# Two-stage graph attention, feed-forward layer and layer normalisations over batched graphs

A Trainium2 kernel in raw Bass, and a series of changes to it. Each change is traced through the code, then its result is given.

The kernel runs edge attention and then node attention as 2 * S steps, one head pair of a four-graph group per step, and follows them with a feed-forward layer of K hidden chunks per group. Weights and activations are split into a high and a low part, and each projection is built from passes over these parts into PSUM. The sync queue issues the loads and stores, the PE multiplies and transposes, the scalar engine makes the high parts of inputs and weights, biases and exponentials, the vector engine makes the low parts, `e_hi`, masks and normalisations, and the pool engine computes inverse deviations. Each queue runs its own program with a short prologue, a loop over pairs of groups and a tail. Counting semaphores such as `w_lo_done`, `exp_done`, `h_used` and `y_mm` are the only order between the queues, and many buffers have two slots.

## The inputs

The reference program's inputs, by name, type and shape:

~~~text
x: float32 [64, 128, 512]
adj: float32 [64, 128, 128]
L0_gnn_n2e_q_w: float32 [512, 512]
L0_gnn_n2e_q_b: float32 [512]
L0_gnn_n2e_k_w: float32 [512, 512]
L0_gnn_n2e_k_b: float32 [512]
L0_gnn_n2e_v_w: float32 [512, 512]
L0_gnn_n2e_v_b: float32 [512]
L0_gnn_e2n_q_w: float32 [512, 512]
L0_gnn_e2n_q_b: float32 [512]
L0_gnn_e2n_k_w: float32 [512, 512]
L0_gnn_e2n_k_b: float32 [512]
L0_gnn_e2n_v_w: float32 [512, 512]
L0_gnn_e2n_v_b: float32 [512]
L0_gnn_norm1_g: float32 [512]
L0_gnn_norm1_b: float32 [512]
L0_gnn_norm2_g: float32 [512]
L0_gnn_norm2_b: float32 [512]
L0_gnn_norm3_g: float32 [512]
L0_gnn_norm3_b: float32 [512]
L0_gnn_ffn_w1: float32 [2048, 512]
L0_gnn_ffn_b1: float32 [2048]
L0_gnn_ffn_w2: float32 [512, 2048]
L0_gnn_ffn_b2: float32 [512]
~~~

## The kernel

This version passes the check below. Parts that the changes do not touch are left out, as marked.

~~~python
from contextlib import ExitStack
import concourse.bass as bass
from concourse import mybir
F32 = mybir.dt.float32
F32R = mybir.dt.float32r
ALU = mybir.AluOpType
ACT = mybir.ActivationFunctionType
AX_X = mybir.AxisListType.X
P = 128
GB = 4
GT = GB * P
HD = 64
PAIR = 2 * HD
EPS = 1e-5
MASKED = -1.0e30
def wait(engine, sem, value):
    if isinstance(value, int) and value <= 0:
        return
    engine.wait_ge(sem, value)
def over_pairs(engine, per_pair, n, body):
    body(0)
    with engine.Fori(1, n // per_pair - 1) as i:
        body(i * per_pair)
    body(n - per_pair)
def gnn_kernel(nc, a, out):
    NB, N, D = a["x"].shape
    edgesT = nc.dram_tensor("edgesT_scratch", [NB, D, N], F32, kind="Internal").ap()
    nodes = nc.dram_tensor("nodes_scratch", [NB, N, D], F32, kind="Internal").ap()
# ... lines 29 to 39 left out
    C = D // P
    S = NB // GB * C
    ALL = 2 * S
    assert C == GB and D == GT and S % (2 * C) == 0 and S >= 6 * C
    SCALE = float(HD) ** -0.5
    EDGES, NODES = 0, 1
    H = dram["w1"].shape[1]
    K = H // P
    U = NB // GB * K
# ... lines 49 to 51 left out
    with ExitStack() as ctx:
        def sb(label, shape, dt=F32):
            return ctx.enter_context(nc.sbuf_tensor(f"att_{label}", shape, dt))
        def ps(label, shape):
            return ctx.enter_context(nc.psum_tensor(f"att_{label}", shape, F32))
        def sem(label):
            return ctx.enter_context(nc.semaphore(f"att_{label}"))
        def tile(label, dt=F32R):
            return sb(label, [P, 4, 512], dt)[:]
        def both_types(label, shape=(P, 4, 512)):
            with nc.sbuf_tensor(f"att_{label}_f32", list(shape), F32) as place:
                as_f32 = place[:]
            return as_f32, sb(f"{label}_f32r", list(shape), F32R)[:]
# ... lines 65 to 127 left out
        CONSTS = 5 * 16
# ... lines 129 to 163 left out
        def live(i):
            return not isinstance(i, int) or 0 <= i < ALL
        def attention_of(i, ph):
            if isinstance(i, int):
                return NODES if i >= S else EDGES
            return ph
        def slot_count(i, parity):
            return (i - parity) * 8 + 16
# ... lines 172 to 180 left out
        def node_weights_in(s):
            short_steps = (1, 2, 3, 5, 6, 7)
            if isinstance(s, int) and s in short_steps:
                first = 3 * C + 2 * short_steps.index(s)
                return first, first + 1
            return ()
        def first_edge_chunks(s):
            if isinstance(s, int) and s == S - 3:
                return 0, 1
            if isinstance(s, int) and s == S - 2:
                return 2, 3
            return ()
        def live_unit(u):
            return not isinstance(u, int) or 0 <= u < U
        rest = sorted([(k, ("w2", k)) for k in range(K)] + [(i // C * C - 1, ("w1", i)) for i in range(C, NW1)])
        need, rest = rest, [piece for _, piece in rest]
        in_unit = [rest[:4], rest[4:6], rest[6:7], rest[7:8]] + [rest[n:n + 4] for n in range(8, len(rest), 4)]
        assert all(at_most >= k for k, unit in enumerate(in_unit) for at_most, piece in sorted(need) if piece in unit)
        order = [("w1", i) for i in range(C)] + rest
        at = {piece: n for n, piece in enumerate(order)}
        def piece_of(tiles, piece):
            kind, i = piece
            if kind == "w1":
                return tiles[i // C][:, i % C]
            return tiles[i // 4][:, i % 4]
        def group_slot(b):
            return slice(b * P, (b + 1) * P)
        w1_beside = {ALL - 4: (0, 1), ALL - 3: (2, 3)}
        nodes_beside = {ALL - 4: (0,), ALL - 3: (1,), ALL - 2: (2, 3)}
        def beside(plan, s):
            return plan.get(s, ()) if isinstance(s, int) else ()
        KEEP = 10
        def kept(u):
            return isinstance(u, int) and u >= U - K + KEEP
        def hidden_parts(u, k):
            if kept(u) and k >= KEEP + 2:
                return n_hi[0][:, k - KEEP - 2], n_lo[0][:, k - KEEP - 2]
            return h_hi[:, k % 2], h_lo[:, k % 2]
        def tail_bank(t):
            if isinstance(t, int) and t > ALL - GB:
                return ps_t[(t - ALL + GB - 1) % 2]
            return ps_tok
        block = ctx.enter_context(nc.Block())
        @block.sync
        def _(sp):
            def load_x(n, c, group_start, ph):
                wait(sp, x_lo_done, n - 1)
                graph = group_start - S * attention_of(group_start, ph)
                sp.dma_start(x_raw[:, c % 2].rearrange("f (b n) -> f b n", b=GB), dram["xT"][bass.ds(graph, GB), c * P:(c + 1) * P, :]
                             .rearrange("b f n -> f b n")).then_inc(x_in[c % 2], 16)
            def load_e(n, c, group_start):
# ... lines 232 to 235 left out
                if isinstance(n, int) and n == 0:
                    sp.wait_ge(w_lo_done, 6 * C)
                wait(sp, e_full_done, n - 1)
                sp.dma_start(e_raw[:, c % 2].rearrange("f (b n) -> f b n", b=GB),
                             dram["edgesT"][bass.ds(group_start, GB), c * P:(c + 1) * P, :]
                             .rearrange("b f n -> f b n")).then_inc(e_in[c % 2], 16)
            def load_adj(group_start, par, ph):
                att = attention_of(group_start, ph)
                graph = group_start - S * att
                sp.dma_start(mask[:, par].rearrange("i (b j) -> i b j", b=GB),
                             dram["adj" if att else "adjT"][bass.ds(graph, GB)]
                             .rearrange("b i j -> i b j")).then_inc(adj_in, 16)
            def load_w(i):
                wait(sp, w_lo_done, i - 3)
                sp.dma_start(w_raw[:, i % 4], dram["w"][i // (3 * C)]["qkv"[i // C % 3]]
                             [(i % C) * P:(i % C + 1) * P, :]).then_inc(w_in[i % 4], 16)
            def load_nodes(t0, par):
                for b in range(GB):
                    sp.dma_start(rows[par][:, b], dram["nodes"][t0 + b]).then_inc(nodes_in[par], 16)
            def load_ffw(n):
                kind, i = order[n]
                src = (dram["w1"][(i % C) * P:(i % C + 1) * P, (i // C) * D:(i // C + 1) * D] if kind == "w1"
                       else dram["w2"][i * P:(i + 1) * P, :])
                wait(sp, ffw_lo_done, n - 3)
                sp.dma_start(w_stage[:, n % 4], src).then_inc(ffw_in[n % 4], 16)
            for c in range(2):
                load_x(c, c, 0, EDGES)
                load_w(c)
            load_w(2)
            load_w(3)
            for c in range(2, C):
                load_x(c, c, 0, EDGES)
            for att in (EDGES, NODES):
                sp.dma_start(q_bias[:, att], dram["q_b"][att]).then_inc(biases_in, 16)
                sp.dma_start(k_bias[:, att], dram["k_b"][att]).then_inc(biases_in, 16)
            for i in range(C, 3 * C):
                load_w(i)
                if i == 2 * C - 1:
                    load_adj(0, 0, EDGES)
                    sp.dma_start(ident[:], dram["ident"]).then_inc(consts_in, 16)
            sp.dma_start(gain[:], dram["gain"]).then_inc(consts_in, 16)
            sp.dma_start(shift[:], dram["shift"]).then_inc(consts_in, 16)
            for att in (EDGES, NODES):
                sp.dma_start(v_bias[:, att], dram["v_b"][att].partition_broadcast(P)).then_inc(consts_in, 16)
            load_x(4, 0, GB, EDGES)
            load_x(5, 1, GB, EDGES)
            for i in range(3 * C, 3 * C + 4):
                load_w(i)
            def step(s, m, par, ph):
                t = s - 5
                group = s - m
                if live(t + 1):
                    wait(sp, summed, t)
                    slot = (m - 4) % 2
                    graph = t + 1 - S * attention_of(t + 1, ph)
                    sp.dma_start(x_res[:, slot], dram["x"][graph]).then_inc(res_in[slot], 16)
                if isinstance(s, int) and s == S + 2 * C - 1:
                    for i in range(2):
                        sp.wait_ge(edges_st[i], 8 * S)
                if isinstance(s, int) and s == ALL - C - 1:
                    sp.wait_ge(q_mm, ALL - C)
                    sp.wait_ge(k_mm, ALL - C)
                    sp.wait_ge(e_lo_done, S)
                    for i in range(2):
                        sp.wait_ge(nodes_st[i], slot_count(i + 2, i))
                    load_nodes(0, 0)
                    for n in range(4):
                        load_ffw(n)
                    for key, dst in (("gain2", gain2), ("shift2", shift2), ("b1", b1)):
                        sp.dma_start(dst[:], dram[key]).then_inc(columns_in, 16)
                for n in beside(w1_beside, s):
                    load_ffw(n + 4)
                if m == 0 and live(s + GB):
                    wait(sp, masked, 2 * s)
                    load_adj(s + GB, 1 - par, ph)
                if m == 3 and live(group + 2 * GB):
                    for c in range(2):
                        n = group + 2 * GB + c
                        load_x(n, c, group + 2 * GB, ph)
                        if attention_of(n, ph) == NODES:
                            load_e(n - S, c, group + 2 * GB - S)
                if m == 0 and live(s + GB):
                    for c in range(2, C):
                        n = s + GB + c
                        load_x(n, c, s + GB, ph)
                        if attention_of(n, ph) == NODES and not (isinstance(s, int) and s + GB == S):
                            load_e(n - S, c, s + GB - S)
                if isinstance(s, int) and s == S - 3:
# ... lines 324 to 328 left out
                if live(t):
                    slot = (m - 5) % 2
                    if attention_of(t, ph) == EDGES:
                        wait(sp, et_sb, t + 1)
                        sp.dma_start(dram["edgesT"][t].rearrange("(c f) n -> f c n", c=C),
                                     normedT[:, slot].rearrange("f (c n) -> f c n", c=C)).then_inc(edges_st[slot], 16)
                    else:
                        wait(sp, normed_done, t + 1)
                        sp.dma_start(dram["nodes"][t - S], normed[:, slot]).then_inc(nodes_st[slot], 16)
            def pair(start, ph):
                for j in range(2 * C):
                    step(start + j, j % C, j // C, ph)
# ... lines 341 to 349 left out
            for key, dst in (("g2_row", g2_rows), ("bn2_row", b2_rows), ("b2_row", x_res[:, 0]),
                             ("g3_row", g3_rows), ("bn3_row", b3_rows)):
                sp.dma_start(dst, dram[key].partition_broadcast(P)).then_inc(rows_in, 16)
            for n in range(16, len(order)):
                load_ffw(n)
            sp.wait_ge(b2_summed, 1)
            def group(t0, par):
                first = isinstance(t0, int) and t0 == 0
                for b in range(GB):
                    if not first:
                        t = t0 - GB + b
                        load_residual(t, b % 2)
                        if b >= 1:
                            store(t - 1, 1 - par, b - 1)
                if not first:
                    store(t0 - 1, 1 - par, GB - 1)
                if not (isinstance(t0, int) and t0 + GB >= NB):
                    if first:
                        sp.wait_ge(ffw_lo_done, len(order))
                    else:
                        for i in range(2):
                            sp.wait_ge(out_st[i], t0 * 8)
                    load_nodes(t0 + GB, 1 - par)
            def load_residual(t, i):
                wait(sp, sum4, t - 1)
                sp.dma_start(x_res[:, i], dram["x"][t]).then_inc(xr_in[i], 16)
            def store(t, par, b):
                wait(sp, final, t + 1)
                sp.dma_start(dram["out"][t], rows[par][:, b]).then_inc(out_st[b % 2], 16)
            def two_groups(start):
                group(start, 0)
                group(start + GB, 1)
# ... lines 382 to 386 left out
            for i in range(2):
                sp.wait_ge(out_st[i], 8 * NB)
        @block.tensor
        def _(pe):
# ... lines 391 to 398 left out
            def kv_source(par, att):
                if att == EDGES:
                    return x_hi[par], x_lo[par]
                return e_hi[par], e_lo[par]
# ... lines 403 to 408 left out
            def project_k(s1, m1, par, att, before=None):
                out_chunk = slice(m1 * PAIR, (m1 + 1) * PAIR)
                kv_hi, kv_lo = kv_source(par, att)
                wait(pe, k_sb, s1)
                three_passes(ps_proj[1][:], lambda c: w_hi[att]["k"][:, c, out_chunk],
                             lambda c: w_lo[att]["k"][:, c, out_chunk],
                             lambda c: kv_hi[:, c], lambda c: kv_lo[:, c], before).then_inc(k_mm, 1)
            def project_v(s, b, par, att):
                tokens = slice(b * P, (b + 1) * P)
                kv_hi, kv_lo = kv_source(par, att)
                if b == 0:
                    wait(pe, q_sb, s + 2)
                elif b == 1:
                    wait(pe, k_sb, s + 2)
                else:
                    wait(pe, v_sb, s + b - 1)
                three_passes(ps_proj[b % 2][:], lambda c: kv_hi[:, c, tokens], lambda c: kv_lo[:, c, tokens],
                             lambda c: w_hi[att]["v"][:, c], lambda c: w_lo[att]["v"][:, c]).then_inc(v_mm, 1)
            def transposes(t0, par, c):
                if c == 0:
                    wait(pe, nodes_in[par], ((t0 - GB * par) * 8 + 64))
                first = isinstance(t0, int) and t0 == 0
                if isinstance(t0, int) and t0 == GB and c == 0:
                    pe.wait_ge(scaled, ALL)
                bank = ps_tok if first else ps_t[c % 2]
                wait(pe, n_full_done, c if first else t0 + c - 1)
                for b in range(GB):
                    mm = pe.transpose(bank[:, group_slot(b)], rows[par][:, b, c * P:(c + 1) * P], ident[:])
                mm.then_inc(t_mm, 1)
            def hidden_chunk(t0, u, k, par):
# ... lines 439 to 446 left out
                mm.then_inc(h_mm, 1)
            def add_chunk(u, k, graphs=range(GB)):
                wait(pe, h_lo_done, u + 1)
                chunk_hi, chunk_lo = hidden_parts(u, k)
                for b in graphs:
                    toks = group_slot(b)
                    if isinstance(u, int) and u == 0 and b == GB - 1:
                        pe.wait_ge(scaled, ALL - GB + 1)
                    pe.matmul(ps_y[b][:], chunk_hi[:, toks], w2_hi[k // 4][:, k % 4], start=(k == 0), stop=False)
                    pe.matmul(ps_y[b][:], chunk_hi[:, toks], w2_lo[k // 4][:, k % 4], start=False, stop=False)
                    mm = pe.matmul(ps_y[b][:], chunk_lo[:, toks], w2_hi[k // 4][:, k % 4], start=False, stop=(k == K - 1))
                    if k == K - 1:
                        mm.then_inc(y_mm, 1)
                if k < K - 1 and not kept(u):
                    mm.then_inc(h_used, 2 if k == K - 2 else 1)
            def first_hidden_chunk(k):
                pe.wait_ge(n_lo_done, C)
                pe.wait_ge(ffw_lo_done, C)
                hidden_chunk(0, k, k, 0)
            def first_q_chunk(c):
                pe.wait_ge(x_lo_done, c + 1)
                pe.wait_ge(w_lo_done, c + 1)
            def first_k_chunk(c):
                pe.wait_ge(w_lo_done, C + c + 1)
            project_q(0, 0, 0, EDGES, first_q_chunk)
            project_k(0, 0, 0, EDGES, first_k_chunk)
            def back_to_rows(t, b, par, group_end):
                wait(pe, o_sb, group_end)
                if isinstance(t, int) and t > ALL - GB:
                    pe.wait_ge(masked, 2 * ALL)
                    if t == ALL - 1:
                        pe.wait_ge(scaled, t - 1)
                else:
                    wait(pe, scaled, t)
                    for c in beside(nodes_beside, t + 4 if isinstance(t, int) else t):
                        pe.wait_ge(n_full_done, c + 1)
                for c in range(C):
                    mm = pe.transpose(tail_bank(t)[:, c * P:(c + 1) * P], outT[par][:, c, b * P:(b + 1) * P], ident[:])
                mm.then_inc(tok_mm, 1)
            def step(s, m, par, ph):
# ... lines 487 to 520 left out
                if live(s + 1):
                    att = attention_of(s + 1, ph)
                    if m == 3:
                        wait(pe, x_lo_done, s + 1 + C)
                        if att == NODES:
                            wait(pe, e_lo_done, s + 1 + C - S)
                            if isinstance(s, int) and s + 1 == S:
                                pe.wait_ge(w_lo_done, 6 * C)
                    elif m == 1:
                        wait(pe, v_sb, s - 1 + C)
                    par1 = par if m < 3 else 1 - par
                    project_q(s + 1, (m + 1) % C, par1, att)
                    for c in beside(nodes_beside, s)[:1]:
                        pe.wait_ge(scaled, s - 4)
                        transposes(0, 0, c)
                    project_k(s + 1, (m + 1) % C, par1, att)
                    for c in beside(nodes_beside, s)[1:]:
                        transposes(0, 0, c)
                if isinstance(s, int) and s == 0:
                    pe.wait_ge(w_lo_done, 3 * C)
                if m == 0 and live(s):
                    for b in range(GB):
                        project_v(s, b, par, attention_of(s, ph))
                if isinstance(s, int) and s == 0:
                    pe.wait_ge(consts_in, CONSTS)
                if live(s):
                    for hh in range(2):
                        wait(pe, exp_done, 2 * s + hh + 1)
                        for b in range(GB):
                            mm = pe.transpose(ps_pt[hh][:, b * P:(b + 1) * P], probs[:, hh, b * P:(b + 1) * P], ident[:])
                        mm.then_inc(pt_mm, 1)
                if live(t) and attention_of(t, ph) == EDGES:
                    wait(pe, normed_done, t + 1)
                    wait(pe, o_sb, s)
                    wait(pe, et_sb, t)
                    for c in range(C):
                        mm = pe.transpose(ps_o[:, c * P:(c + 1) * P], normed[:, (m - 5) % 2, c * P:(c + 1) * P], ident[:])
                    mm.then_inc(et_mm, 1)
                if live(t + 1):
                    back_to_rows(t + 1, m, 1 - par, s - m)
            def pair(start, ph):
                for j in range(2 * C):
                    step(start + j, j % C, j // C, ph)
# ... lines 564 to 567 left out
            def group(t0, par):
                first = isinstance(t0, int) and t0 == 0
                last = isinstance(t0, int) and t0 + GB >= NB
                for k in range(K):
                    u = 4 * t0 + k
                    if k == 0 and not first:
                        wait(pe, n_lo_done, t0 + C)
                    if first and k % C == 0:
                        pe.wait_ge(ffw_lo_done, at[("w1", k + C - 1)] + 1)
                    if not (first and k < 2):
                        hidden_chunk(t0, u, k, par)
                    if first and k == 3:
                        back_to_rows(ALL - 1, GB - 1, 1, ALL)
                    if TR0 <= k < TR0 + C and not last:
                        transposes(t0 + GB, 1 - par, k - TR0)
                    if live_unit(u - 1) and not kept(u - 1):
                        if first:
                            pe.wait_ge(ffw_lo_done, at[("w2", k - 1)] + 1)
                        if k == 1:
                            wait(pe, y_added, t0)
                        add_chunk(u - 1, (k - 1) % K)
            def two_groups(start):
                group(start, 0)
                group(start + GB, 1)
            over_pairs(pe, 2 * GB, NB, two_groups)
            for b in range(GB):
                for k in range(KEEP, K):
                    add_chunk(U - K + k, k, (b,))
        @block.scalar
        def _(act):
            def make_x_hi(n, c, par, step0):
                wait(act, x_in[c % 2], slot_count(n, c % 2))
                wait(act, q_mm, step0)
                wait(act, k_mm, step0)
                wait(act, v_mm, step0)
                act.copy(x_hi[par][:, c], x_raw[:, c % 2]).then_inc(x_hi_done, 1)
            def make_e_full(n, c):
                wait(act, e_in[c % 2], slot_count(n, c % 2))
                wait(act, e_lo_done, n)
                act.activation(e_full, e_raw[:, c % 2], ACT.Identity,
                               scale=gain[:, c:c + 1], bias=shift[:, c:c + 1]).then_inc(e_full_done, 1)
            def next_group(s, c, par, ph):
                n = s + C + c
                if attention_of(n, ph) == NODES and not (isinstance(s, int) and s + C == S):
                    make_e_full(n - S, c)
                make_x_hi(n, c, 1 - par, s)
            def make_w_hi(i):
                act.wait_ge(w_in[i % 4], 16 * (i // 4 + 1))
                act.copy(w_hi[i // (3 * C)]["qkv"[i // C % 3]][:, i % C], w_raw[:, i % 4]).then_inc(w_hi_done, 1)
            def copy_q(s1, m1, att):
                wait(act, q_mm, s1 + 1)
                wait(act, s_mm, 2 * (s1 - 1))
                act.activation(qT[:, m1 % 2], ps_proj[0][:], ACT.Identity, scale=SCALE,
                               bias=q_bias_scaled[:, att, m1:m1 + 1]).then_inc(q_sb, 1)
            def copy_k(s1, m1, att):
                wait(act, k_mm, s1 + 1)
                wait(act, s_mm, 2 * (s1 - 1))
                act.activation(kT[:, m1 % 2], ps_proj[1][:], ACT.Identity,
                               bias=k_bias[:, att, m1:m1 + 1]).then_inc(k_sb, 1)
            def split_ffw(n):
                act.wait_ge(ffw_in[n % 4], 16 * (n // 4 + 1))
                dst = piece_of(w1_hi if order[n][0] == "w1" else w2_hi, order[n])
                if order[n] == ("w2", 3 * C):
                    act.wait_ge(tok_mm, ALL)
                act.copy(dst, w_stage[:, n % 4]).then_inc(ffw_hi_done, 1)
# ... lines 633 to 642 left out
                make_x_hi(c, c, 0, 0)
                make_w_hi(c)
            make_w_hi(2)
            make_w_hi(3)
            for c in range(2, C):
                make_x_hi(c, c, 0, 0)
            act.wait_ge(biases_in, 4 * 16)
            act.mul(q_bias_scaled[:], q_bias[:], SCALE).then_inc(bias_done, 1)
            for i in range(C, 2 * C):
                make_w_hi(i)
            act.wait_ge(bias_done, 1)
            copy_q(0, 0, EDGES)
            copy_k(0, 0, EDGES)
            for i in range(2 * C, 3 * C):
                make_w_hi(i)
            act.wait_ge(consts_in, CONSTS)
            def exponentials(s, m, hh, par):
                wait(act, max_done, 2 * s + hh + 1)
                wait(act, pt_mm, 2 * (s - 1) + hh + 1)
                for b in range(GB):
                    e = act.activation(probs[:, hh, b * P:(b + 1) * P], scores[:, hh, b * P:(b + 1) * P], ACT.Exp,
                                       bias=negmax[:, hh, b:b + 1],
                                       accum_out=rowsum[:, par, b, 2 * m + hh:2 * m + hh + 1])
                e.then_inc(exp_done, 1)
            def step(s, m, par, ph):
                t = s - 6
                if live(s - 1):
                    wait(act, pt_mm, 2 * (s - 1) + 1)
                    wait(act, av_mm, s - 1)
                    act.copy(probsT[:, 0], ps_pt[0][:]).then_inc(pt0_sb, 1)
                for i in node_weights_in(s):
                    make_w_hi(i)
                for c in first_edge_chunks(s)[:1]:
                    make_e_full(c, c)
                for n in beside(w1_beside, s):
# ... lines 678 to 698 left out
                if m == 0 and live(s + C):
                    next_group(s, 0, par, ph)
                for c in first_edge_chunks(s)[1:]:
                    make_e_full(c, c)
                if live(s + 1):
                    copy_k(s + 1, (m + 1) % C, att)
                for c in beside(nodes_beside, s)[1:]:
                    node_chunk(0, c)
# ... lines 707 to 715 left out
            def pair(start, ph):
                for j in range(2 * C):
                    step(start + j, j % C, j // C, ph)
# ... lines 719 to 726 left out
            def group(t0, par):
                first = isinstance(t0, int) and t0 == 0
                last = isinstance(t0, int) and t0 + GB >= NB
                for k in range(K):
                    u = 4 * t0 + k
                    if not (first and k == 0):
                        gelu(u, k)
                    if first and k < len(in_unit):
                        for piece in in_unit[k]:
                            split_ffw(at[piece])
                    if TR0 <= k < TR0 + C and not last:
                        node_chunk(t0 + GB, k - TR0)
            def two_groups(start):
                group(start, 0)
                group(start + GB, 1)
            over_pairs(act, 2 * GB, NB, two_groups)
        @block.vector
        def _(dve):
            def split_e(n, c, par):
                wait(dve, e_full_done, n + 1)
                if isinstance(n, int) and n == 0:
                    dve.wait_ge(v_mm, S)
                elif isinstance(n, int) and n == C:
                    dve.wait_ge(q_mm, S)
                dve.tensor_copy(e_hi[par][:, c], e_full).then_inc(e_hi_done, 1)
                wait(dve, e_hi_done, n + 1)
                dve.tensor_tensor(e_lo[par][:, c], e_full, e_hi[par][:, c].bitcast(F32),
                                  ALU.subtract).then_inc(e_lo_done, 1)
# ... lines 755 to 758 left out
            def make_w_lo(i):
                dve.wait_ge(w_hi_done, i + 1)
                att, w = i // (3 * C), "qkv"[i // C % 3]
                dve.tensor_tensor(w_lo[att][w][:, i % C], w_raw[:, i % 4], w_hi[att][w][:, i % C].bitcast(F32),
                                  ALU.subtract).then_inc(w_lo_done, 1)
            def make_mask(step0, par):
                wait(dve, adj_in, step0 * 4 + 16)
                dve.tensor_scalar(mask[:, par], mask[:, par], 0.0, MASKED,
                                  ALU.is_le, ALU.mult).then_inc(mask_done, C)
            def split_ffw(n):
                dve.wait_ge(ffw_hi_done, n + 1)
                kind = order[n][0]
                hi = piece_of(w1_hi if kind == "w1" else w2_hi, order[n])
                lo = piece_of(w1_lo if kind == "w1" else w2_lo, order[n])
                dve.tensor_tensor(lo, w_stage[:, n % 4], hi.bitcast(F32), ALU.subtract).then_inc(ffw_lo_done, 1)
# ... lines 774 to 790 left out
            def step(s, m, par, ph):
# ... lines 792 to 797 left out
                    wait(dve, exp_done, 2 * s)
                    dve.reciprocal(rowinv[:, 1 - par], rowsum[:, 1 - par])
                if live(s):
                    if m == 0:
                        wait(dve, mask_done, s + C)
                    for hh in range(2):
                        wait(dve, s_mm, 2 * s + hh + 1)
                        wait(dve, exp_done, 2 * (s - 1) + hh + 1)
                        dve.tensor_tensor(scores[:, hh], ps_s[hh][:], mask[:, par], ALU.add).then_inc(masked, 1)
                        wait(dve, masked, 2 * s + hh + 1)
                        dve.tensor_reduce(negmax[:, hh], scores[:, hh].rearrange("p (b j) -> p b j", j=P), AX_X,
                                          ALU.max, negate=True).then_inc(max_done, 1)
                for c in first_edge_chunks(s)[:1]:
                    split_e(c, c, 0)
                if live(t):
                    b = (m - 5) % GB
                    slot = (m - 5) % 2
                    tpar = 1 - par if m else par
                    wait(dve, tok_mm, t + 1)
                    wait(dve, normed_done, t)
                    dve.tensor_tensor(tok[:].rearrange("p (h d) -> p h d", d=HD),
                                      tail_bank(t)[:].rearrange("p (h d) -> p h d", d=HD),
                                      rowinv[:, tpar, b].unsqueeze(2).to_broadcast([P, 2 * C, HD]),
                                      ALU.mult).then_inc(scaled, 1)
                    wait(dve, scaled, t + 1)
                    wait(dve, res_biased, t + 1)
# ... lines 824 to 836 left out
                    dve.tensor_scalar(normed[:, slot], tok[:], mv[:, 0:1], rstd[:], ALU.subtract,
                                      ALU.mult).then_inc(normed_done, 1)
                if m == 0 and live(s + C):
                    for c in range(C):
                        n = s + C + c
                        if attention_of(n, ph) == NODES and not (isinstance(s, int) and s + C == S):
                            split_e(n - S, c, 1 - par)
                        make_x_lo(n, c, 1 - par)
                if m == 2 and live(s - m + C):
                    make_mask(s - m + C, 1 - par)
                for i in node_weights_in(s):
                    make_w_lo(i)
                for c in first_edge_chunks(s)[1:]:
                    split_e(c, c, 0)
                for n in beside(w1_beside, s):
                    split_ffw(n)
                for c in beside(nodes_beside, s):
                    node_chunk(0, 0, c)
            def pair(start, ph):
                for j in range(2 * C):
                    step(start + j, j % C, j // C, ph)
            over_groups(dve, 2 * C, pair)
            def add_output(t, par, b):
                wait(dve, y_mm, t + 1)
                wait(dve, res_done, t + 1)
                dve.tensor_tensor(rows[par][:, b], ps_y[b][:], rows[par][:, b], ALU.add).then_inc(y_added, 1)
            def first_stats(t, par, b, added):
                i = b % 2
                wait(dve, y_added, added)
                wait(dve, sum4, t - 1)
                dve.bn_stats(stats3[:, i], rows[par][:, b]).then_inc(st3, 1)
                dve.wait_ge(st3, 1)
                wait(dve, st3, t + 1)
                dve.bn_aggr(mv3[:, i], stats3[:, i]).then_inc(mv3_done, 1)
            def middle(t, par, b):
                z, i = rows[par][:, b], b % 2
                wait(dve, mv3_done, t + 1)
                dve.scalar_tensor_tensor(z, z, mv3[:, i, 0:1], g3_rows, ALU.subtract, ALU.mult).then_inc(centred, 1)
                wait(dve, centred, t + 1)
                wait(dve, rstd3_done, t + 1)
                wait(dve, xb_done, t + 1)
                dve.scalar_tensor_tensor(z, z, rstd3[:, i:i + 1], x_res[:, i], ALU.mult, ALU.add).then_inc(sum4, 1)
                wait(dve, sum4, t + 1)
                wait(dve, final, t - 1)
                dve.bn_stats(stats4[:, i], z).then_inc(st4, 1)
                dve.wait_ge(st4, 1)
                wait(dve, st4, t + 1)
                dve.bn_aggr(mv4[:, i], stats4[:, i]).then_inc(mv4_done, 1)
            def last_norm(t, par, b):
                z, i = rows[par][:, b], b % 2
                wait(dve, rstd4_done, t + 1)
                dve.tensor_scalar(z, z, mv4[:, i, 0:1], rstd4[:, i:i + 1], ALU.subtract, ALU.mult).then_inc(final, 1)
            def finish(t0, par, k):
                for b in range(GB):
                    t = t0 - GB + b
                    if k == 0:
                        add_output(t, par, b)
                    if k == 1 + 2 * b:
                        first_stats(t, par, b, t0)
                    if k == 2 + 2 * b:
                        middle(t, par, b)
                    if k == 3 + 2 * b:
                        last_norm(t, par, b)
            def split_hidden(u, k, t0):
                wait(dve, gelu_done, u + 1)
                if k == 1:
                    wait(dve, y_mm, t0)
                elif not (kept(u) and k >= KEEP + 2):
                    wait(dve, h_used, u - 1 if k else u)
                chunk_hi, chunk_lo = hidden_parts(u, k)
# ... lines 907 to 915 left out
            def group(t0, par):
                first = isinstance(t0, int) and t0 == 0
                last = isinstance(t0, int) and t0 + GB >= NB
                for k in range(K):
                    u = 4 * t0 + k
                    if not (first and k == 0):
                        split_hidden(u, k, t0)
                    pieces = in_unit[k] if first and k < len(in_unit) else []
                    if first and 1 <= k < GB:
                        for piece in pieces:
                            split_ffw(at[piece])
                        s = ALL + 1 + k
                        step(s, s % C, (s // C) % 2, NODES)
                    elif first and k == 0:
                        for piece in pieces[:2]:
                            split_ffw(at[piece])
                        step(ALL + 1, 1, 0, NODES)
                        for piece in pieces[2:]:
                            split_ffw(at[piece])
                    else:
                        for piece in pieces:
                            split_ffw(at[piece])
                    if first and k == K - 1:
                        dve.wait_ge(rows_in, 5 * 16)
                    if not first:
                        finish(t0, 1 - par, k)
                    if TR0 <= k < TR0 + C and not last:
                        node_chunk(t0 + GB, 1 - par, k - TR0)
            def two_groups(start):
                group(start, 0)
                group(start + GB, 1)
            over_pairs(dve, 2 * GB, NB, two_groups)
            for i in range(GB + 2):
                if i < GB:
                    add_output(NB - GB + i, 1, i)
                    first_stats(NB - GB + i, 1, i, NB - GB + i + 1)
                if 1 <= i <= GB:
                    middle(NB - GB + i - 1, 1, i - 1)
                if i >= 2:
                    last_norm(NB - GB + i - 2, 1, i - 2)
        @block.gpsimd
        def _(pool):
            pool.memset(eps[:], EPS)
            pool.memset(minus_half[:], -0.5).then_inc(const_done, 1)
            pool.wait_ge(const_done, 1)
            pool.wait_ge(consts_in, CONSTS)
            def item(t, slot, ph):
                wait(pool, res_in[slot], slot_count(t, slot))
                pool.tensor_tensor(x_res[:, slot], x_res[:, slot], v_bias[:, ph], ALU.add).then_inc(res_biased, 1)
                wait(pool, mv_done, t + 1)
                wait(pool, normed_done, t)
                pool.tensor_tensor(var_eps[:], mv[:, 1:2], eps[:], ALU.add).then_inc(eps_done, 1)
                wait(pool, eps_done, t + 1)
                pool.tensor_tensor(rstd[:], var_eps[:], minus_half[:], ALU.pow).then_inc(rstd_done, 1)
            def two(start, ph):
                item(start, 0, ph)
                item(start + 1, 1, ph)
# ... lines 973 to 984 left out
            def add_shift(t, i):
                wait(pool, xr_in[i], slot_count(t, i))
                pool.tensor_tensor(x_res[:, i], x_res[:, i], b3_rows, ALU.add).then_inc(xb_done, 1)
            def first_rstd(t, i):
                wait(pool, mv3_done, t + 1)
                wait(pool, sum4, t - 1)
                pool.tensor_tensor(ve3[:, i:i + 1], mv3[:, i, 1:2], eps[:], ALU.add).then_inc(ve3_done, 1)
                wait(pool, ve3_done, t + 1)
                pool.tensor_tensor(rstd3[:, i:i + 1], ve3[:, i:i + 1], minus_half[:], ALU.pow).then_inc(rstd3_done, 1)
            def last_rstd(t, i):
                wait(pool, mv4_done, t + 1)
                wait(pool, final, t - 1)
                pool.tensor_tensor(ve4[:, i:i + 1], mv4[:, i, 1:2], eps[:], ALU.add).then_inc(ve4_done, 1)
                wait(pool, ve4_done, t + 1)
                pool.tensor_tensor(rstd4[:, i:i + 1], ve4[:, i:i + 1], minus_half[:], ALU.pow).then_inc(rstd4_done, 1)
            def group(t0, par):
                if not (isinstance(t0, int) and t0 == 0):
                    for b in range(GB):
                        t = t0 - GB + b
                        add_shift(t, b % 2)
                        first_rstd(t, b % 2)
                        last_rstd(t, b % 2)
                residual(t0, par)
            def two_groups(start):
                group(start, 0)
                group(start + GB, 1)
            over_pairs(pool, 2 * GB, NB, two_groups)
            t = NB - GB
            add_shift(t, 0)
            add_shift(t + 1, 1)
            first_rstd(t, 0)
            for b in range(1, GB):
                first_rstd(t + b, b % 2)
                last_rstd(t + b - 1, (b - 1) % 2)
                if b + 1 < GB:
                    add_shift(t + b + 1, (b + 1) % 2)
            last_rstd(NB - 1, 1)
def lay_out(inputs):
    import numpy as np
    def columns(v):
        return np.ascontiguousarray(np.asarray(v).reshape(-1, P).T)
    x, adj = np.asarray(inputs["x"]), np.asarray(inputs["adj"])
    arrays = {"x": x, "xT": np.ascontiguousarray(x.transpose(0, 2, 1)), "adj": adj,
              "adjT": np.ascontiguousarray(adj.transpose(0, 2, 1)), "ident": np.eye(P, dtype=np.float32)}
    pre = "L0_gnn_"
    for w in ("n2e_q", "n2e_k", "n2e_v", "e2n_q", "e2n_k", "e2n_v"):
        arrays[w + "_w"] = np.ascontiguousarray(np.asarray(inputs[pre + w + "_w"]).T)
        b = np.asarray(inputs[pre + w + "_b"])
        arrays[w + "_b"] = b if w[-1] == "v" else columns(b)
    for w in ("ffn_w1", "ffn_w2"):
        arrays[w] = np.ascontiguousarray(np.asarray(inputs[pre + w]).T)
    arrays["ffn_b1"] = columns(inputs[pre + "ffn_b1"])
    arrays["ffn_b2"] = np.asarray(inputs[pre + "ffn_b2"])
    arrays["norm1_g"], arrays["norm1_b"] = columns(inputs[pre + "norm1_g"]), columns(inputs[pre + "norm1_b"])
    arrays["norm2_gc"], arrays["norm2_bc"] = columns(inputs[pre + "norm2_g"]), columns(inputs[pre + "norm2_b"])
    for w in ("norm2_g", "norm2_b", "norm3_g", "norm3_b"):
        arrays[w] = np.asarray(inputs[pre + w])
    return arrays
def kernel(**inputs):
# ... lines 1044 to 1049 left out
    for name, a in lay_out(inputs).items():
        arrays[f"in_{name}_dram"] = a
        args[name] = nc.dram_tensor(f"in_{name}_dram", a.shape, _mybir.dt.from_np(a.dtype), kind="ExternalInput").ap()
    shape = inputs["x"].shape
    out = nc.dram_tensor("out_0_dram", shape, _mybir.dt.from_np(_np.dtype("float32")), kind="ExternalOutput").ap()
# ... lines 1055 to 1058 left out
~~~

## The check

Each version is built for the chip and then run in the instruction-level simulator with its race detector on. The run must end, and the outputs must be finite and agree with the reference within bounds. A version can fail by a data race (a PSUM bank conflict among them), a semaphore race, a deadlock, NaN or inf, wrong values, a read of memory that it has not written, or a refusal by the build. The simulator fills memory that was never written with NaN and refuses most reads of bytes that still belong to an earlier tile.

## Change 1, to the kernel above

~~~diff
--- before.py
+++ after.py
@@ -541,8 +541,6 @@
                 if m == 0 and live(s):
                     for b in range(GB):
                         project_v(s, b, par, attention_of(s, ph))
-                if isinstance(s, int) and s == 0:
-                    pe.wait_ge(consts_in, CONSTS)
                 if live(s):
                     for hh in range(2):
                         wait(pe, exp_done, 2 * s + hh + 1)
@@ -580,7 +578,7 @@
                         back_to_rows(ALL - 1, GB - 1, 1, ALL)
                     if TR0 <= k < TR0 + C and not last:
                         transposes(t0 + GB, 1 - par, k - TR0)
-                    if live_unit(u - 1) and not kept(u - 1):
+                    if live_unit(u - 1):
                         if first:
                             pe.wait_ge(ffw_lo_done, at[("w2", k - 1)] + 1)
                         if k == 1:
@@ -590,9 +588,7 @@
                 group(start, 0)
                 group(start + GB, 1)
             over_pairs(pe, 2 * GB, NB, two_groups)
-            for b in range(GB):
-                for k in range(KEEP, K):
-                    add_chunk(U - K + k, k, (b,))
+            add_chunk(U - 1, K - 1)
         @block.scalar
         def _(act):
             def make_x_hi(n, c, par, step0):
~~~

The PE no longer waits for `consts_in` in step 0, and the last group's `kept` chunks are added to `ps_y` inside the main loop, with one closing `add_chunk(U - 1, K - 1)`. Two things are to be checked: whether `ident` has landed before the PE's first transpose of `probs`, and whether the slots from `hidden_parts` hold each kept chunk until `add_chunk` has read it.

`consts_in` gets 16 from each of five loads: `ident`, `gain`, `shift` and two of `v_bias`, which makes `CONSTS = 5 * 16`. The scalar queue passes `act.wait_ge(consts_in, CONSTS)` before its first `exponentials`, and those alone raise `exp_done`. At s = 0 the PE's transposes of `probs` stand behind `wait(pe, exp_done, 2 * s + hh + 1)`, a wait for at least 1, so all 80 counts, `ident` included, are in by then.

`u = 4 * t0 + k` gives four graphs 16 units, so K is 16 and `kept` covers chunks 10 to 15 of the last group. `hidden_parts` puts chunks 10 and 11 in slots 0 and 1 of `h_hi` and `h_lo`, and chunks 12 to 15 in slots 0 to 3 of `n_hi[0]` and `n_lo[0]`. These are six chunks in six slots, and no later `split_hidden` names any of them. Each `add_chunk` waits for `h_lo_done` at u + 1 before it reads. Kept adds raise no `h_used`, but the last wait on it asks for U - 6, which chunk 9 supplies. Every kept chunk therefore lies intact when read.

Verdict: it passes the check.

Result: the version passed the check.

## Change 2, to the kernel above

~~~diff
--- before.py
+++ after.py
@@ -193,9 +193,8 @@
         def live_unit(u):
             return not isinstance(u, int) or 0 <= u < U
         rest = sorted([(k, ("w2", k)) for k in range(K)] + [(i // C * C - 1, ("w1", i)) for i in range(C, NW1)])
-        need, rest = rest, [piece for _, piece in rest]
-        in_unit = [rest[:4], rest[4:6], rest[6:7], rest[7:8]] + [rest[n:n + 4] for n in range(8, len(rest), 4)]
-        assert all(at_most >= k for k, unit in enumerate(in_unit) for at_most, piece in sorted(need) if piece in unit)
+        rest = [piece for _, piece in rest]
+        in_unit = [rest[:4]] + [rest[n:n + 3] for n in range(4, len(rest), 3)]
         order = [("w1", i) for i in range(C)] + rest
         at = {piece: n for n, piece in enumerate(order)}
         def piece_of(tiles, piece):
~~~

The feed-forward weight pieces are regrouped in `in_unit` as four, then threes, and the assertion about their deadlines is removed. Two things are to be checked: whether every piece is split no later than the unit in which the PE needs it, and whether `load_ffw` for each piece can be issued without waiting on a vector step placed after the `split_ffw` that needs it.

`u = 4 * t0 + k` makes K 16, so `rest` has 28 pieces. Their sorted deadlines are 0, 1, 2, five 3s, 4, 5, 6, five 7s, 8, 9, 10, five 11s, and 12 to 15. Cut into four and then threes, units 1 to 8 begin with deadlines 3, 3, 6, 7, 8, 11, 11 and 13. None lies below its unit, so no piece is split too late for the PE.

`order` puts four w1 pieces in front, so unit 3 holds pieces 14, 15 and 16. At k = 3 of the first group the vector queue runs `split_ffw(at[piece])` for these before `step` with s = ALL + 4. `split_ffw(16)` needs `ffw_hi_done` at 17. The scalar queue's `split_ffw(16)` needs `ffw_in[0]` at 80, and pieces 0, 4, 8 and 12 give 64.

The missing 16 comes from `for n in range(16, len(order)):`, which the sync queue reaches after its attention steps. Its store for t = ALL - 1 stands behind `wait(sp, normed_done, t + 1)`, and the vector step ALL + 4 supplies that count. Vector waits for scalar, scalar for sync, and sync for vector: none can move.

Verdict: it deadlocks.

Result: the version deadlocked.

~~~text
DeadlockException: Deadlock detected!
simulate(): machine quiescent with 42 timeline(s) still parked — deadlock:
  core 0 I-10001: parked on SemWait { wait: SyncWait { sync_type: semaphore, id: 155, ant_name: Some("att_ffw_in0"), wait_mode: sem_ge_imm, wait_value: Some(80), wait_reg: None }, receive_overhead_ns: 8 }
  core 0 I-10003: parked on DeviceAcquire { device: Engine { engine: Activation, component: WAIT_STAGE }, role: OTHER, parts: DeviceParts { mask: 65535, mode: 0 } }
  core 0 I-12376: parked on SemWait { wait: SyncWait { sync_type: semaphore, id: 159, ant_name: Some("att_ffw_hi_done"), wait_mode: sem_ge_imm, wait_value: Some(17), wait_reg: None }, receive_overhead_ns: 7 }
  core 0 I-12378: parked on DeviceAcquire { device: Engine { engine: DVE, component: WAIT_STAGE }, role: OTHER, parts: DeviceParts { mask: 65535, mode: 0 } }
[cut]
~~~

## Change 3, to the kernel above

This one passes the check and is taken as given; later changes start from it.

~~~diff
--- before.py
+++ after.py
@@ -270,9 +270,8 @@
                 sp.dma_start(k_bias[:, att], dram["k_b"][att]).then_inc(biases_in, 16)
             for i in range(C, 3 * C):
                 load_w(i)
-                if i == 2 * C - 1:
-                    load_adj(0, 0, EDGES)
-                    sp.dma_start(ident[:], dram["ident"]).then_inc(consts_in, 16)
+            load_adj(0, 0, EDGES)
+            sp.dma_start(ident[:], dram["ident"]).then_inc(consts_in, 16)
             sp.dma_start(gain[:], dram["gain"]).then_inc(consts_in, 16)
             sp.dma_start(shift[:], dram["shift"]).then_inc(consts_in, 16)
             for att in (EDGES, NODES):
@@ -307,6 +306,7 @@
                     load_ffw(n + 4)
                 if m == 0 and live(s + GB):
                     wait(sp, masked, 2 * s)
+                    wait(sp, mask_done, s + C)
                     load_adj(s + GB, 1 - par, ph)
                 if m == 3 and live(group + 2 * GB):
                     for c in range(2):
@@ -652,9 +652,10 @@
                 make_w_hi(i)
             act.wait_ge(bias_done, 1)
             copy_q(0, 0, EDGES)
-            copy_k(0, 0, EDGES)
             for i in range(2 * C, 3 * C):
                 make_w_hi(i)
+                if i == 2 * C + 1:
+                    copy_k(0, 0, EDGES)
             act.wait_ge(consts_in, CONSTS)
             def exponentials(s, m, hh, par):
                 wait(act, max_done, 2 * s + hh + 1)
@@ -807,8 +808,6 @@
                         wait(dve, masked, 2 * s + hh + 1)
                         dve.tensor_reduce(negmax[:, hh], scores[:, hh].rearrange("p (b j) -> p b j", j=P), AX_X,
                                           ALU.max, negate=True).then_inc(max_done, 1)
-                for c in first_edge_chunks(s)[:1]:
-                    split_e(c, c, 0)
                 if live(t):
                     b = (m - 5) % GB
                     slot = (m - 5) % 2
@@ -846,7 +845,7 @@
                     make_mask(s - m + C, 1 - par)
                 for i in node_weights_in(s):
                     make_w_lo(i)
-                for c in first_edge_chunks(s)[1:]:
+                for c in first_edge_chunks(s):
                     split_e(c, c, 0)
                 for n in beside(w1_beside, s):
                     split_ffw(n)
@@ -945,14 +944,14 @@
                 group(start, 0)
                 group(start + GB, 1)
             over_pairs(dve, 2 * GB, NB, two_groups)
-            for i in range(GB + 2):
-                if i < GB:
-                    add_output(NB - GB + i, 1, i)
-                    first_stats(NB - GB + i, 1, i, NB - GB + i + 1)
-                if 1 <= i <= GB:
-                    middle(NB - GB + i - 1, 1, i - 1)
-                if i >= 2:
-                    last_norm(NB - GB + i - 2, 1, i - 2)
+            for b in range(GB):
+                t = NB - GB + b
+                add_output(t, 1, b)
+                first_stats(t, 1, b, t + 1)
+                if b:
+                    last_norm(t - 1, 1, b - 1)
+                middle(t, 1, b)
+            last_norm(NB - 1, 1, GB - 1)
         @block.gpsimd
         def _(pool):
             pool.memset(eps[:], EPS)
@@ -1012,13 +1011,11 @@
             t = NB - GB
             add_shift(t, 0)
             add_shift(t + 1, 1)
-            first_rstd(t, 0)
-            for b in range(1, GB):
+            for b in range(GB):
                 first_rstd(t + b, b % 2)
-                last_rstd(t + b - 1, (b - 1) % 2)
-                if b + 1 < GB:
+                if 1 <= b < GB - 1:
                     add_shift(t + b + 1, (b + 1) % 2)
-            last_rstd(NB - 1, 1)
+                last_rstd(t + b, b % 2)
 def lay_out(inputs):
     import numpy as np
     def columns(v):
~~~

## Change 4, on top of change 3

~~~diff
--- before.py
+++ after.py
@@ -270,8 +270,9 @@
                 sp.dma_start(k_bias[:, att], dram["k_b"][att]).then_inc(biases_in, 16)
             for i in range(C, 3 * C):
                 load_w(i)
-            load_adj(0, 0, EDGES)
-            sp.dma_start(ident[:], dram["ident"]).then_inc(consts_in, 16)
+                if i == 2 * C - 1:
+                    load_adj(0, 0, EDGES)
+                    sp.dma_start(ident[:], dram["ident"]).then_inc(consts_in, 16)
             sp.dma_start(gain[:], dram["gain"]).then_inc(consts_in, 16)
             sp.dma_start(shift[:], dram["shift"]).then_inc(consts_in, 16)
             for att in (EDGES, NODES):
@@ -306,7 +307,6 @@
                     load_ffw(n + 4)
                 if m == 0 and live(s + GB):
                     wait(sp, masked, 2 * s)
-                    wait(sp, mask_done, s + C)
                     load_adj(s + GB, 1 - par, ph)
                 if m == 3 and live(group + 2 * GB):
                     for c in range(2):
@@ -808,6 +808,8 @@
                         wait(dve, masked, 2 * s + hh + 1)
                         dve.tensor_reduce(negmax[:, hh], scores[:, hh].rearrange("p (b j) -> p b j", j=P), AX_X,
                                           ALU.max, negate=True).then_inc(max_done, 1)
+                for c in first_edge_chunks(s)[:1]:
+                    split_e(c, c, 0)
                 if live(t):
                     b = (m - 5) % GB
                     slot = (m - 5) % 2
@@ -845,7 +847,7 @@
                     make_mask(s - m + C, 1 - par)
                 for i in node_weights_in(s):
                     make_w_lo(i)
-                for c in first_edge_chunks(s):
+                for c in first_edge_chunks(s)[1:]:
                     split_e(c, c, 0)
                 for n in beside(w1_beside, s):
                     split_ffw(n)
~~~

The first `load_adj` and the `ident` load return to the middle of the weight loads, the `mask_done` wait is dropped, and the first `split_e` of step `S - 3` moves ahead of the normalisation. Two things are to be checked: whether `adj_in` can reach 16 only through the first `load_adj` when `make_mask` waits, and whether `e_hi[0]` is free when `split_e` writes it.

The sync queue issues `load_adj(0, 0, EDGES)` between `load_w(7)` and `load_w(8)`. At s = 0 `wait(sp, masked, 2 * s)` is skipped, but `load_w(15)` has already waited for `w_lo_done` at 12. Twelve `make_w_lo` need `w_hi_done` at 12, so `make_w_hi(11)` saw `w_in[3]` at 48 and `load_w(11)` is complete. Both loads span 128 partitions and use 16 engines. By the Trainium skill's page "DMA: Bandwidth & Descriptors", an engine takes its ring in order, and its semaphore write lands after its earlier writes. The first `load_adj` has thus given its 16 before the second is issued. From s = 4 on, `masked` at 2 * s lies past `make_mask(s)`.

The moved calls are `split_e(0, 0, 0)` in step S - 3 and `split_e(2, 2, 0)` in step S - 2. The first waits for `v_mm` at S, which is four `project_v` in each of S / 4 edge groups, the last in step S - 4. `kv_source` gives `e_hi` to the PE only for NODES, first in step S - 1 behind `e_lo_done` at 4. The PE reads nothing of `e_hi[0]` in between.

Verdict: it passes the check.

Result: the version passed the check.
